# A change to a kernel

A Trainium2 kernel in raw Bass. Each change is traced through the code before it is run; then its result is given, and at the end why.

## The inputs

From the reference program:

~~~python
kernel_name = 'mk_gnn_preln_d1_gnn_r64_0878eb'
_drawn_inputs = setup_inputs
def setup_inputs(seed: int=0):
    np.random.seed(seed)
    _w = jnp.asarray
    def _rec_inputs():
        import jax
        import jax.numpy as jnp
        _gk = jax.random.key(seed)
        x = -0.000202 + 1 * jax.random.normal(jax.random.fold_in(_gk, 1), (100000, 64), jnp.float32)
        src = jax.random.randint(jax.random.fold_in(_gk, 2), (25000,), 0, 100000, jnp.int32)
        dst = jax.random.randint(jax.random.fold_in(_gk, 3), (25000,), 0, 100000, jnp.int32)
        _o = jnp.argsort(dst, stable=True)
        src = src[_o]
        dst = dst[_o]
        edge_attr_32 = 0.000189758 + 1.00013 * jax.random.normal(jax.random.fold_in(_gk, 11), (25000, 32), jnp.float32)
        return (x, src, dst, edge_attr_32)
    x, src, dst, edge_attr_32 = _rec_inputs()
    def _L0_gnn_setup():
        import jax, jax.numpy as jnp
        import numpy as np
        N_NODES = 100000
        N_EDGES = 25000
        NODE_F = 64
        EDGE_F = 32
        BN_EPS = 1e-05
        key = jax.random.key(seed)
        ks = jax.random.split(key, 8)
        in_dim = 2 * NODE_F + EDGE_F
        scale = 1.0 / np.sqrt(in_dim)
        return {'node_attrs': jax.random.normal(ks[0], (N_NODES, NODE_F), jnp.float32), 'edge_index': jax.random.randint(ks[1], (2, N_EDGES), 0, N_NODES, jnp.int64), 'edge_attrs': jax.random.normal(ks[2], (N_EDGES, EDGE_F), jnp.float32), 'W_f': jax.random.normal(ks[3], (in_dim, NODE_F), jnp.float32) * scale, 'b_f': jnp.zeros((NODE_F,), jnp.float32), 'W_s': jax.random.normal(ks[4], (in_dim, NODE_F), jnp.float32) * scale, 'b_s': jnp.zeros((NODE_F,), jnp.float32), 'gamma': jnp.ones((NODE_F,), jnp.float32), 'beta': jnp.zeros((NODE_F,), jnp.float32)}
    _L0_gnn_all = _L0_gnn_setup()
    _L0_gnn_in = {k: v for k, v in _L0_gnn_all.items() if k in ('W_f', 'b_f', 'W_s', 'b_s', 'gamma', 'beta')}
    del _L0_gnn_all
    return {'x': x, 'src': src, 'dst': dst, 'edge_attr_32': edge_attr_32, 'L0_gnn_W_f': _L0_gnn_in['W_f'], 'L0_gnn_b_f': _L0_gnn_in['b_f'], 'L0_gnn_W_s': _L0_gnn_in['W_s'], 'L0_gnn_b_s': _L0_gnn_in['b_s'], 'L0_gnn_gamma': _L0_gnn_in['gamma'], 'L0_gnn_beta': _L0_gnn_in['beta']}
def setup_inputs(seed=0):
    import zlib
    import numpy as np
    out = dict(_drawn_inputs(seed))
    spreads = {'L0_gnn_b_f': (0.0, 0.8),
     'L0_gnn_b_s': (0.0, 0.8),
     'L0_gnn_gamma': (1.0, 0.2),
     'L0_gnn_beta': (0.0, 0.1)}
    factors = {}
    for name, (base, spread) in spreads.items():
        noise = np.random.default_rng([zlib.crc32(name.encode()), seed]).standard_normal(out[name].shape)
        drawn = base * np.exp(spread * noise) if base else spread * noise
        out[name] = jnp.asarray(drawn.astype(out[name].dtype))
    for name, factor in factors.items():
        out[name] = (out[name] * factor).astype(out[name].dtype)
    return out
~~~

## The kernel

This version passes the check below. Parts that the changes do not touch are left out, as marked.

~~~python
from contextlib import ExitStack
import concourse.bass as bass
from concourse import mybir
F32 = mybir.dt.float32
BF16 = mybir.dt.bfloat16
I32 = mybir.dt.int32
ALU = mybir.AluOpType
ACT = mybir.ActivationFunctionType
AX = mybir.AxisListType
P = 128
NODES, EDGES, F, EF = 100000, 25000, 64, 32
EPS = 1e-5
TILES = 4
GATHERED = 2 * TILES
BULK = 16
ROWS = GATHERED + BULK
E_COLS = EDGES // P
E_REST = EDGES - P * E_COLS
ALL_TILES = E_COLS + 1
GROUPS = ALL_TILES // TILES
LAST = GROUPS - 1
N_ROWS = NODES // P
N_REST = NODES - P * N_ROWS
LAST_ROWS = N_ROWS - BULK * LAST
UNROLL = 6
ITERS = LAST // UNROLL
SKEW = 4
STEPS = GROUPS + SKEW
SLOTS = 3
G_SLOTS = 6
SPILL = 19
KEPT_ROWS = (GROUPS - SPILL) * BULK
ACC_FIRST = 8
CATCH_UP = (24, 32, 40)
ZERO_PARTS = 16
ZERO_EARLY = 5
DUMP = (TILES + 1) * P
# ... lines 38 to 40 left out
S_BLK = 32
K_BLK = 32
BLOCKS = [(r, min(S_BLK, SPILL * BULK - r)) for r in range(0, SPILL * BULK, S_BLK)]
SPILLED_BLOCKS = len(BLOCKS)
BLOCKS += [(r, min(K_BLK, N_ROWS - r)) for r in range(SPILL * BULK, N_ROWS, K_BLK)]
NB = len(BLOCKS)
M_BUFS = 9
SQ_ROWS = 20
SQ_BANKS = (4, 5, 6)
Y_ROWS = 32
BANK_ROWS = 8
PSUM_BANKS = 8
Y_FIRST = 4
Y_BLOCK = 12
Y_AHEAD = 3
WHOLE_SHIFTS = 4
TAIL_ROWS = 13
TAIL_SQ = 5
SPLIT = 3
class Group:
    def __init__(self, it, off):
        self.it, self.off = it, off
    def back(self, n):
        return Group(self.it, self.off - n)
    @property
    def known(self):
        return isinstance(self.it, int)
    @property
    def n(self):
        return self.it * UNROLL + self.off
    def slot(self, ring):
        return self.off % ring
    def uses(self, ring):
        return self.it * (UNROLL // ring) + self.off // ring
    def exists(self):
        return not self.known or 0 <= self.n < GROUPS
    def nodes(self):
        return not self.known or SKEW <= self.n < STEPS
    @property
    def first_row(self):
        return 0 if self.exists() else GATHERED
    @property
    def end_row(self):
        return ROWS if self.nodes() else GATHERED
def wait_group(eng, sem, g, per=1):
    if not g.known or g.n >= 0:
        eng.wait_ge(sem, per * (g.n + 1) if per > 1 else g.n + 1)
def in_steps(g):
    return not g.known or 0 <= g.n < STEPS
def run_groups(eng, step, extra):
    for u in range(UNROLL):
        step(Group(0, u))
    with eng.Fori(1, ITERS) as it:
        for u in range(UNROLL):
            step(Group(it, u))
    for u in range(GROUPS - LAST + extra):
        step(Group(ITERS, u))
def build(nc, x, src, dst, ea, w_f, b_f, w_s, b_s, gamma, beta, out, msgs, y_spill):
    x_rows = x[0:P * N_ROWS, :].rearrange("(p r) f -> p r f", p=P)
    ea_tiles = ea[0:P * E_COLS, :].rearrange("(p t) f -> p t f", p=P)
    m_rows = msgs[0:P * N_ROWS, :].rearrange("(p r) f -> p r f", p=P)
    out_rows = out[0:P * N_ROWS, :].rearrange("(p r) f -> p r f", p=P)
    with ExitStack() as outer:
        def sem(name):
            return outer.enter_context(nc.semaphore(name))
        def keep(name, shape, dt=F32):
            return outer.enter_context(nc.sbuf_tensor(name, shape, dt))
        y_kept = keep("y_kept", [P, KEPT_ROWS, F])
        ones = keep("ones", [P, P])
        ident = keep("ident", [P, P])
# ... lines 111 to 117 left out
def stage_one(nc, sem, x, src, dst, ea, w_f, b_f, w_s, b_s, msgs, y_spill,
              x_rows, ea_tiles, m_rows, y_kept, ones, ident, eps_col, one_col, msg_sum):
    with ExitStack() as ctx:
        def sb(name, shape, dt=F32):
            return ctx.enter_context(nc.sbuf_tensor(name, shape, dt))
        def ps(name, shape):
            return ctx.enter_context(nc.psum_tensor(name, shape, F32))
# ... lines 125 to 222 left out
        X_LAST, EA_LAST = 2, 3
# ... lines 224 to 267 left out
            def load(g):
                if g.nodes():
                    load_nodes(g)
                if g.exists():
                    load_edges(g)
# ... lines 273 to 302 left out
        def _(pool):
            pool.sem_inc(slots_free, UNROLL - 1)
            pool.memset(ident[:, :], 0.0).then_inc(masks_set, 1)
            pool.memset(upto[:, :], 1.0).then_inc(masks_set, 1)
            pool.wait_ge(masks_set, 2)
            pool.affine_select(out=ident[:, :], in_=ident[:, :], compare_op=ALU.not_equal, fill=1.0,
                               base=0, pattern=[[-1, P]], channel_multiplier=1).then_inc(masks_made, 1)
            pool.affine_select(out=upto[:, :], in_=upto[:, :], compare_op=ALU.is_ge, fill=0.0,
                               base=0, pattern=[[-1, P]], channel_multiplier=1).then_inc(masks_made, 1)
            def gather(n, tiles):
                if n >= G_SLOTS:
                    pool.wait_ge(centred, n - G_SLOTS + 1)
                for j in tiles:
                    for c in range(2):
                        pool.indirect_dma_start(
                            xg[:, n % G_SLOTS, 2 * j + c, :], None, x,
                            bass.IndirectOffsetOnAxis(ap=ids[:, c, n * TILES + j:n * TILES + j + 1], axis=0),
                        ).then_inc(gathered[n % G_SLOTS], 16)
            def accumulate(n):
                pool.wait_ge(comb_copied, n + 1)
                pool.wait_ge(target_done, n + 1)
                if n:
                    pool.wait_ge(accumulated, 16 * TILES * n)
                pool.sem_inc(slots_free, 1)
                for j in range(TILES):
                    pool.indirect_dma_start(
                        msgs, bass.IndirectOffsetOnAxis(ap=target[:, n % UNROLL, j:j + 1], axis=0),
                        comb[:, n % UNROLL, j, :], None, compute_op=ALU.add,
                    ).then_inc(accumulated, 16)
            pool.wait_ge(ids_main, 32)
            behind = 0
            for n in range(GROUPS):
                if n == LAST:
                    pool.wait_ge(ids_rest, 64)
                gather(n, range(0, TILES // 2))
                if n in CATCH_UP:
                    accumulate(behind)
                    behind += 1
                gather(n, range(TILES // 2, TILES))
                if n == ACC_FIRST:
                    pool.wait_ge(table_zeroed, 16 * (ZERO_PARTS + 2))
                if n >= ACC_FIRST:
                    accumulate(behind)
                    behind += 1
            for n in range(behind, GROUPS):
                accumulate(n)
            pool.wait_ge(accumulated, 16 * ALL_TILES)
# ... lines 350 to 383 left out
            def stage_sources(g):
                wait_group(dve, target_done, g.back(UNROLL))
                dve.tensor_copy(own_b[:, g.slot(UNROLL), :, :], src_b[:, :, bass.ds(g.n * TILES, TILES)])
                dve.tensor_copy(own[:, g.slot(UNROLL), :],
                                src_f[:, bass.ds(g.n * TILES, TILES)]).then_inc(own_staged, 1)
            def less_mean(g, rows, x_of):
                n = rows.stop - rows.start
                return dve.scalar_tensor_tensor(
                    out=xc[:, g.slot(2), rows, :], in0=row_sum[:, rows].unsqueeze(2).to_broadcast([P, n, F]),
                    scalar=-1.0 / F, in1=x_of, op0=ALU.mult, op1=ALU.add)
# ... lines 394 to 404 left out
            def centre_edges(g):
                slot, rows = g.slot(G_SLOTS), slice(0, GATHERED)
                dve.wait_ge(gathered[slot], 16 * GATHERED * g.uses(G_SLOTS) + 16 * GATHERED)
                wait_group(dve, centred, g.back(1))
                dve.tensor_reduce(row_sum[:, rows], xg[:, slot, :, :], AX.X, ALU.add).then_inc(edges_summed, 1)
                wait_group(dve, edges_summed, g)
                wait_group(dve, z_turned, g.back(2))
                less_mean(g, rows, xg[:, slot, :, :]).then_inc(centred, 1)
            def sum_squares(g):
                wait_group(dve, squared, g)
                wait_group(dve, lnv_done, g.back(1))
                rows = slice(g.first_row, g.end_row)
                dve.tensor_reduce(row_ssq[:, rows], sq[:, rows, :], AX.X, ALU.add).then_inc(ssq_done, 1)
            def count_not_later(g, b):
                if b == 0:
                    wait_group(dve, src_spread, g)
                    wait_group(dve, later_done, g.back(1))
                ins = dve.scalar_tensor_tensor(
                    out=not_later[:, b, :], in0=ps_src[:, b, :], scalar=own[:, g.slot(UNROLL), b:b + 1],
                    in1=upto[:, :], op0=ALU.is_equal, op1=ALU.mult, accum_out=no_later[:, b:b + 1])
                if b == TILES - 1:
                    ins.then_inc(not_later_done, 1)
# ... lines 427 to 441 left out
            def softplus(g):
                wait_group(dve, spl_done, g)
                wait_group(dve, msg_done, g.back(1))
                wait_group(dve, gate_done, g.back(1))
                dve.scalar_tensor_tensor(out=soft[:, :, :], in0=ps_v[g.slot(2)][:, :, :], scalar=0.0, in1=spl[:, :, :],
                                         op0=ALU.max, op1=ALU.add).then_inc(soft_done, 1)
            def normalise(g):
                wait_group(dve, rstd_done, g)
                rows = slice(g.first_row, g.end_row)
                h = xc[:, g.slot(2), rows, :]
                dve.scalar_tensor_tensor(out=h, in0=h, scalar=0.0,
                                         in1=row_rstd[:, rows].unsqueeze(2)
                                         .to_broadcast([P, g.end_row - g.first_row, F]),
                                         op0=ALU.max, op1=ALU.mult).then_inc(h_done, 1)
# ... lines 456 to 472 left out
            def message(g):
                wait_group(dve, gate_done, g)
                wait_group(dve, comb_done, g.back(1))
                dve.tensor_tensor(msg[:, :, :], gate[:, :, :], soft[:, :, F:2 * F], ALU.mult).then_inc(msg_done, 1)
# ... lines 477 to 547 left out
            def square(g):
                wait_group(act, centred, g)
                wait_group(act, ssq_done, g.back(1))
                rows = slice(g.first_row, g.end_row)
                act.activation(sq[:, rows, :], xc[:, g.slot(2), rows, :], ACT.Square).then_inc(squared, 1)
            def rstd(g):
                wait_group(act, ssq_done, g)
                wait_group(act, rstd_done, g.back(1))
                rows = slice(g.first_row, g.end_row)
                act.activation(row_lnv[:, rows], row_ssq[:, rows], ACT.Ln, bias=eps_col[:, 0:1],
                               scale=1.0 / F).then_inc(lnv_done, 1)
                wait_group(act, lnv_done, g)
                wait_group(act, h_done, g.back(1))
                act.activation(row_rstd[:, rows], row_lnv[:, rows], ACT.Exp, scale=-0.5).then_inc(rstd_done, 1)
            def gates(g):
                wait_group(act, soft_done, g)
                wait_group(act, msg_done, g.back(1))
                act.activation(gate[:, :, :], soft[:, :, 0:F], ACT.Exp, scale=-1.0).then_inc(gate_done, 1)
            def copy_turned(g):
                wait_group(act, ea_turned, g)
                wait_group(act, v_done, g.back(1))
                act.activation(ea_t[:, :], ps_e, ACT.Copy).then_inc(ea_copied, 1)
                wait_group(act, z_turned, g)
                act.activation(z_t[:, :, :], ps_z[:, :, :], ACT.Copy).then_inc(z_copied, 1)
            def softplus_log(g):
                wait_group(act, v_done, g)
                wait_group(act, soft_done, g.back(1))
                act.activation(spl[:, :, :], ps_v[g.slot(2)][:, :, :], ACT.Abs).then_inc(spl_steps, 1)
                act.wait_ge(spl_steps, 2 * g.n + 1)
                act.activation(spl[:, :, :], spl[:, :, :], ACT.Exp, scale=-1.0).then_inc(spl_steps, 1)
                act.wait_ge(spl_steps, 2 * g.n + 2)
                act.activation(spl[:, :, :], spl[:, :, :], ACT.Ln, bias=one_col[:, 0:1]).then_inc(spl_done, 1)
# ... lines 580 to 592 left out
            def copy_comb(g):
                wait_group(act, comb_done, g)
                wait_group(act, slots_free, g)
                act.activation(comb[:, g.slot(UNROLL), :, :], ps_c, ACT.Copy).then_inc(comb_copied, 1)
            def spill(g):
                wait_group(act, y_done, g)
                row = (g.n - SKEW) * BULK
                act.dma_start(y_spill[:, bass.ds(row, BULK), :],
                              y_kept[:, bass.ds(row, BULK), :]).then_inc(spilled, 16)
# ... lines 602 to 631 left out
        def _(pe):
# ... lines 633 to 635 left out
            pe.matmul(ps_sum[:, :, :].rearrange("p t f -> p (t f)"), zeros[:, 0:P], zeros[:, 0:TILES * F], start=True, stop=True,
                      skip_group_check=True).then_inc(sum_started, 1)
            def turn_edges(g):
                extra = 16 * (EA_LAST - 1) if g.known and g.n == LAST else 0
                pe.wait_ge(ea_loaded[g.slot(SLOTS)], 16 * g.uses(SLOTS) + 16 + extra)
                wait_group(pe, ea_copied, g.back(1))
                wait_group(pe, comb_copied, g.back(2))
                pe.transpose(ps_e, eas[:, g.slot(SLOTS), :, :].rearrange("p t f -> p (t f)"),
                             ident[:, :]).then_inc(ea_turned, 1)
            def spread_sources(g):
                wait_group(pe, same_done, g.back(1))
                wait_group(pe, not_later_done, g.back(1))
                wait_group(pe, own_staged, g)
                for j in range(TILES):
                    for c in range(2):
                        ins = pe.matmul(ps_src[:, j, :], own_b[:, g.slot(UNROLL), c, j:j + 1].to_broadcast([P, P]),
                                        ident_b[:, :], start=(c == 0), stop=(c == 1))
                ins.then_inc(src_spread, 1)
            def turn_z(g):
                wait_group(pe, h_done, g)
                wait_group(pe, z_copied, g.back(1))
                for j in range(TILES):
                    ins = pe.transpose(ps_z[:, j, :],
                                       xc[:, g.slot(2), 2 * j:2 * j + 2, :].rearrange("p c f -> p (c f)"),
                                       ident[:, :])
                ins.then_inc(z_turned, 1)
# ... lines 662 to 688 left out
            def step(g):
                if g.back(3).exists():
                    combine(g.back(3))
                if g.back(1).exists():
                    turn_z(g.back(1))
                    turn_edges(g.back(1))
                    products(g.back(1))
                    spread_sources(g.back(1))
            run_groups(pe, step, 3)
def stage_two(nc, sem, msgs, y_spill, gamma, beta, out, m_rows, out_rows, y_kept, ones, ident, eps_col, msg_sum):
    with ExitStack() as ctx:
        def sb(name, shape, dt=F32):
            return ctx.enter_context(nc.sbuf_tensor(name, shape, dt))
        m_buf = sb("m_buf", [P, M_BUFS, max(n for _, n in BLOCKS), F])
        m_rest = sb("m_rest", [N_REST, F])
        sq_acc = sb("sq_acc", [P, BANK_ROWS, F])
        sq_row = sb("sq_row", [P, F])
        gam = sb("gam", [P, F])
        bet = sb("bet", [P, F])
        mean = sb("mean", [P, F])
        mean2 = sb("mean2", [P, F])
        var = sb("var", [P, F])
        lnv = sb("lnv", [P, F])
        scale = sb("scale", [P, F])
        shift = sb("shift", [P, F])
        part = sb("part", [P, SPLIT, F], BF16)
        left = sb("left", [P, SPLIT, F])
        own_part = sb("own_part", [P, SPLIT, F], BF16)
        shift_row = sb("shift_row", [P, F], BF16)
        ones_b = sb("ones_b", [SPLIT, P], BF16)
        gram_diag = sb("gram_diag", [P, 2, F])
        sq_tail = sb("sq_tail", [P, F])
        blank = sb("blank", [SPLIT, BANK_ROWS, F], BF16)
        ps_all = ctx.enter_context(nc.psum_tensor("ps_all", [P, 2 * Y_ROWS, F], F32))
        ps_sq = [ps_all[:, i * BANK_ROWS:(i + 1) * BANK_ROWS, :] for i in SQ_BANKS]
        last_bank = (PSUM_BANKS - 1) * BANK_ROWS
        ps_gram = ps_all[:, last_bank:last_bank + 2, :].rearrange("p r f -> p (r f)")
        ps_tot = ps_all[:, last_bank + 2, :]
        m_loaded = [sem(f"m_loaded{i}") for i in range(M_BUFS)]
        tail_loaded = sem("tail_loaded")
        rest_loaded = sem("rest_loaded")
        affine_loaded = sem("affine_loaded")
        y_loaded = [sem(f"y_loaded{i}") for i in range(SPILLED_BLOCKS)]
        rows_squared = sem("rows_squared")
        acc_cleared = sem("acc_cleared")
        rows_added = sem("rows_added")
        acc_reduced = sem("acc_reduced")
        tail_reduced = sem("tail_reduced")
        blank_set = sem("blank_set")
        banks_blank = sem("banks_blank")
        block_crossed = sem("block_crossed")
        diag_taken = sem("diag_taken")
        total_ready = sem("total_ready")
# ... lines 742 to 744 left out
        chain = sem("chain")
        shift_ready = sem("shift_ready")
        split_steps = sem("split_steps")
        split_done = sem("split_done")
        scaled = sem("scaled")
        y_copied = sem("y_copied")
        y_summed = sem("y_summed")
        added = sem("added")
        rest_done = sem("rest_done")
        stored = [sem(f"stored{i}") for i in range(M_BUFS)]
        rest_stored = sem("rest_stored")
        tail_at = BLOCKS[-1][1] - TAIL_ROWS
        def pieces(b):
            n = BLOCKS[b][1]
            if b == NB - 1:
                return [(0, tail_at, BANK_ROWS), (tail_at, TAIL_ROWS, TAIL_SQ)]
            return [(0, n, n * SQ_ROWS // S_BLK)]
        chunks = [(b, r, min(BANK_ROWS, r0 + q - r)) for b in range(NB) for r0, _, q in pieces(b)
                  for r in range(r0, r0 + q, BANK_ROWS)]
        def chunks_of(b):
            return len([c for c in chunks if c[0] <= b])
        held = list(range(NB - M_BUFS, NB))
        order = held + list(range(SPILLED_BLOCKS, NB - M_BUFS)) + list(range(SPILLED_BLOCKS))
        assert len(order) == NB
        rest_row = (LAST - SPILL) * BULK + LAST_ROWS
        def buf_of(i):
            return order[i] % M_BUFS if i < M_BUFS else order[i % M_BUFS] % M_BUFS
        def loads_of(i):
            b = buf_of(i)
            return len([k for k in range(NB) if k % M_BUFS == b]) + len(
                [k for k in range(M_BUFS, i + 1) if buf_of(k) == b])
        def stores_of(i):
            return len([k for k, _, _ in y_parts if k <= i and buf_of(k) == buf_of(i)])
        def y_of(b):
            n = BLOCKS[b][1]
            r0 = BLOCKS[b if b >= SPILLED_BLOCKS else order[takes[b]]][0] - SPILL * BULK
            return y_kept[:, r0:r0 + n, :]
# ... lines 782 to 785 left out
        y_loads = sorted(takes, key=lambda b: takes[b])
        def part_rows(i):
            return {0: BANK_ROWS, 1: Y_ROWS // 2, NB - 2: BANK_ROWS, NB - 1: BANK_ROWS}.get(i, Y_ROWS)
        y_parts = [(i, r, min(part_rows(i), BLOCKS[b][1] - r)) for i, b in enumerate(order)
                   for r in range(0, BLOCKS[b][1], part_rows(i))]
        def sums_of(i):
            return len([k for k, _, _ in y_parts if k <= i])
        bank_of = []
        for _, _, n in y_parts:
            bank_of.append(sum((m + BANK_ROWS - 1) // BANK_ROWS for _, _, m in y_parts[:len(bank_of)]) % PSUM_BANKS)
            assert bank_of[-1] * BANK_ROWS + n <= PSUM_BANKS * BANK_ROWS
        def banks(k):
            return set(range(bank_of[k], bank_of[k] + (y_parts[k][2] + BANK_ROWS - 1) // BANK_ROWS))
        def ps_y(k):
            return ps_all[:, bank_of[k] * BANK_ROWS:bank_of[k] * BANK_ROWS + y_parts[k][2], :]
        def held_by(k):
            return max([j + 1 for j in range(k) if banks(j) & banks(k)], default=0)
        block = ctx.enter_context(nc.Block())
        @block.sync
        def _(sp):
            for b, (r0, _) in enumerate(BLOCKS):
                if b >= M_BUFS:
                    sp.wait_ge(rows_squared, chunks_of(b - M_BUFS))
                    sp.wait_ge(block_crossed, b - M_BUFS + 1)
                for r, n, _ in pieces(b):
                    sp.dma_start(m_buf[:, b % M_BUFS, r:r + n, :], m_rows[:, r0 + r:r0 + r + n, :]
                                 ).then_inc(tail_loaded if r else m_loaded[b % M_BUFS], 16)
            def load_y(b):
                r0, n = BLOCKS[b]
                sp.wait_ge(y_copied, sums_of(takes[b]))
                sp.dma_start(y_of(b), y_spill[:, r0:r0 + n, :]).then_inc(y_loaded[b], 16)
            for b in y_loads[:Y_AHEAD]:
                load_y(b)
            for i in range(M_BUFS, NB):
                r0, n = BLOCKS[order[i]]
                sp.wait_ge(stored[buf_of(i)], 16 * stores_of(i - M_BUFS))
                sp.dma_start(m_buf[:, buf_of(i), 0:n, :], m_rows[:, r0:r0 + n, :]).then_inc(m_loaded[buf_of(i)], 16)
                for b in y_loads[Y_AHEAD + i - M_BUFS:Y_AHEAD + i - M_BUFS + 1]:
                    load_y(b)
        @block.scalar
        def _(act):
            act.dma_start(m_rest[:, :], msgs[P * N_ROWS:NODES, :]).then_inc(rest_loaded, 16)
            for to, row in ((gam, gamma), (bet, beta)):
                act.dma_start(to[:, :], row.rearrange("(a f) -> a f", a=1).to_broadcast([P, F])
                              ).then_inc(affine_loaded, 16)
            def copy_y(k):
                i, r, n = y_parts[k]
                if order[i] < SPILLED_BLOCKS:
                    act.wait_ge(y_loaded[order[i]], 16)
                act.activation(ps_y(k), y_of(order[i])[:, r:r + n, :], ACT.Copy).then_inc(y_copied, 1)
            act.wait_ge(banks_blank, 1)
            for k, (b, r, n) in enumerate(chunks):
                if k >= len(ps_sq):
                    act.wait_ge(rows_added, k - len(ps_sq) + 1)
                act.wait_ge(m_loaded[b % M_BUFS], 16 * (b // M_BUFS + 1))
                if b == NB - 1 and r >= tail_at:
                    act.wait_ge(tail_loaded, 16)
                act.activation(ps_sq[k % len(ps_sq)][:, 0:n, :], m_buf[:, b % M_BUFS, r:r + n, :], ACT.Square
                               ).then_inc(rows_squared, 1)
                if k + 1 == chunks_of(b) and Y_BLOCK <= b < Y_BLOCK + Y_FIRST:
                    copy_y(b - Y_BLOCK)
            act.wait_ge(var_ready, 1)
            act.activation(lnv[:, :], var[:, :], ACT.Ln, bias=eps_col[:, 0:1]).then_inc(ln_ready, 1)
            act.wait_ge(ln_ready, 1)
            act.activation(var[:, :], lnv[:, :], ACT.Exp, scale=-0.5).then_inc(rstd_ready, 1)
            copied = Y_FIRST
            for k in range(-1, len(y_parts)):
                if k >= 0:
                    i, r, n = y_parts[k]
                    r0 = BLOCKS[order[i]][0] + r
                    act.wait_ge(added, k + 1)
                    act.dma_start(out_rows[:, r0:r0 + n, :], m_buf[:, buf_of(i), r:r + n, :]
                                  ).then_inc(stored[buf_of(i)], 16)
                while copied < len(y_parts) and held_by(copied) <= k + 1:
                    if max(banks(copied)) == PSUM_BANKS - 1 and not held_by(copied):
                        act.wait_ge(banks_blank, 2)
                    copy_y(copied)
                    copied += 1
            act.wait_ge(rest_done, 3)
            act.dma_start(out[P * N_ROWS:NODES, :], m_rest[:, :]).then_inc(rest_stored, 16)
            for k in range(M_BUFS):
                last = max(i for i in range(NB) if buf_of(i) == k)
                act.wait_ge(stored[k], 16 * stores_of(last))
            act.wait_ge(rest_stored, 16)
        @block.tensor
        def _(pe):
            def clear(bank):
                return pe.matmul(ps_all[:, bank * BANK_ROWS:(bank + 1) * BANK_ROWS, :], ones_b[:, :], blank[:, :, :],
                                 start=True, stop=True, skip_group_check=True)
            def add_shift(k):
                _, _, n = y_parts[k]
                pe.wait_ge(y_copied, k + 1)
                for c in range(0, n, BANK_ROWS):
                    w = min(BANK_ROWS, n - c)
                    if k < WHOLE_SHIFTS:
                        ins = pe.matmul(ps_y(k)[:, c:c + w, :], ones[0:1, :],
                                        shift[0:1, :].unsqueeze(1).to_broadcast([1, w, F]),
                                        start=False, stop=True, skip_group_check=True)
                    else:
                        ins = pe.matmul(ps_y(k)[:, c:c + w, :], ones_b[:, :],
                                        shift_row[0:SPLIT, :].unsqueeze(1).to_broadcast([SPLIT, w, F]),
                                        start=False, stop=True, skip_group_check=True)
                ins.then_inc(y_summed, 1)
            def cross(rows, w, start):
                return pe.matmul(ps_gram[0:w, 0:w], rows, rows, start=start, stop=True, skip_group_check=True)
            pe.wait_ge(blank_set, 1)
            for bank in range(PSUM_BANKS - 1):
                ins = clear(bank)
            ins.then_inc(banks_blank, 1)
            begun = False
            for b in range(NB):
                pe.wait_ge(m_loaded[b % M_BUFS], 16 * (b // M_BUFS + 1))
                for r0, n, q in pieces(b):
                    if r0:
                        pe.wait_ge(tail_loaded, 16)
                    for r in range(r0 + q, r0 + n, 2):
                        w = min(2, r0 + n - r)
                        ins = cross(m_buf[:, b % M_BUFS, r:r + w, :].rearrange("p r f -> p (r f)"), w * F, not begun)
                        begun = True
                ins.then_inc(block_crossed, 1)
                if b == M_BUFS:
                    pe.wait_ge(rest_loaded, 16)
                    cross(m_rest[:, :], F, False)
            pe.wait_ge(acc_reduced, 1)
            pe.wait_ge(tail_reduced, 1)
            pe.wait_ge(diag_taken, 1)
            pe.matmul(ps_tot, ones[:, :], sq_row[:, :], start=True, stop=False)
            pe.matmul(ps_tot, ones[:, :], sq_tail[:, :], start=False, stop=False)
            for c in range(2):
                ins = pe.matmul(ps_tot, ones[:, :], gram_diag[:, c, :], start=False, stop=(c == 1))
            ins.then_inc(total_ready, 1)
            pe.wait_ge(var_ready, 1)
            clear(PSUM_BANKS - 1).then_inc(banks_blank, 1)
            pe.wait_ge(shift_ready, 1)
            for k in range(len(y_parts)):
                if k == WHOLE_SHIFTS:
                    pe.wait_ge(split_done, 1)
                add_shift(k)
        @block.gpsimd
        def _(pool):
            pool.wait_ge(shift_ready, 1)
            for k in range(SPLIT):
                pool.tensor_copy(part[:, k, :], shift[:, :] if k == 0 else left[:, k, :]).then_inc(split_steps, 1)
                pool.wait_ge(split_steps, 1 + 2 * k)
                if k < SPLIT - 1:
                    pool.tensor_tensor(left[:, k + 1, :], shift[:, :] if k == 0 else left[:, k, :], part[:, k, :],
                                       ALU.subtract).then_inc(split_steps, 1)
                    pool.wait_ge(split_steps, 2 + 2 * k)
            for k in range(SPLIT):
                pool.tensor_scalar(own_part[:, k, :], part[:, k, :], ident[:, k:k + 1], None, ALU.mult
                                   ).then_inc(split_steps, 1)
            pool.wait_ge(split_steps, 3 * SPLIT - 1)
            pool.tensor_tensor(own_part[:, 0, :], own_part[:, 0, :], own_part[:, 1, :], ALU.add).then_inc(split_steps, 1)
            pool.wait_ge(split_steps, 3 * SPLIT)
            pool.tensor_tensor(shift_row[:, :], own_part[:, 0, :], own_part[:, 2, :], ALU.add).then_inc(split_done, 1)
        @block.vector
        def _(dve):
            dve.memset(blank[:, :, :], 0.0)
            dve.memset(ones_b[:, :], 1.0).then_inc(blank_set, 1)
            dve.memset(sq_acc[:, :, :], 0.0).then_inc(acc_cleared, 1)
            dve.tensor_scalar(mean[:, :], msg_sum[:, :], 1.0 / NODES, None, ALU.mult).then_inc(chain, 1)
            dve.wait_ge(chain, 1)
            dve.tensor_tensor(mean2[:, :], mean[:, :], mean[:, :], ALU.mult).then_inc(chain, 1)
            dve.wait_ge(acc_cleared, 1)
            last = len(chunks) - 1
            for k, (_, _, n) in enumerate(chunks[:last]):
                dve.wait_ge(rows_squared, k + 1)
                if k:
                    dve.wait_ge(rows_added, k)
                dve.tensor_tensor(sq_acc[:, 0:n, :], sq_acc[:, 0:n, :], ps_sq[k % len(ps_sq)][:, 0:n, :],
                                  ALU.add).then_inc(rows_added, 1)
            dve.wait_ge(rows_added, last)
            dve.tensor_reduce(sq_row[:, :], sq_acc[:, :, :].rearrange("p r f -> p f r"), AX.X,
                              ALU.add).then_inc(acc_reduced, 1)
            dve.wait_ge(rows_squared, last + 1)
            n = chunks[last][2]
            dve.tensor_reduce(sq_tail[:, :], ps_sq[last % len(ps_sq)][:, 0:n, :].rearrange("p r f -> p f r"), AX.X,
                              ALU.add).then_inc(tail_reduced, 1)
            dve.wait_ge(block_crossed, NB)
            dve.tensor_tensor(gram_diag[:, :, :].rearrange("p r f -> p (r f)"), ps_gram, ident[:, :],
                              ALU.mult).then_inc(diag_taken, 1)
            dve.wait_ge(chain, 2)
            dve.wait_ge(total_ready, 1)
            dve.scalar_tensor_tensor(out=var[:, :], in0=ps_tot, scalar=1.0 / NODES, in1=mean2[:, :],
                                     op0=ALU.mult, op1=ALU.subtract).then_inc(var_ready, 1)
            dve.wait_ge(rstd_ready, 1)
            dve.wait_ge(affine_loaded, 32)
            dve.tensor_tensor(scale[:, :], var[:, :], gam[:, :], ALU.mult).then_inc(chain, 1)
            dve.wait_ge(chain, 3)
            dve.tensor_tensor(mean2[:, :], mean[:, :], scale[:, :], ALU.mult).then_inc(chain, 1)
            dve.wait_ge(chain, 4)
            dve.tensor_tensor(shift[:, :], bet[:, :], mean2[:, :], ALU.subtract).then_inc(shift_ready, 1)
            for k, (i, r, n) in enumerate(y_parts):
                m = m_buf[:, buf_of(i), r:r + n, :]
                dve.wait_ge(m_loaded[buf_of(i)], 16 * loads_of(i))
                dve.tensor_tensor(m, m, scale[:, :].unsqueeze(1).to_broadcast([P, n, F]), ALU.mult).then_inc(scaled, 1)
                dve.wait_ge(scaled, k + 1)
                dve.wait_ge(y_summed, k + 1)
                dve.tensor_tensor(m, m, ps_y(k), ALU.add).then_inc(added, 1)
            dve.tensor_tensor(m_rest[:, :], m_rest[:, :], scale[0:N_REST, :], ALU.mult).then_inc(rest_done, 1)
            dve.wait_ge(rest_done, 1)
            dve.tensor_tensor(m_rest[:, :], m_rest[:, :], y_kept[0:N_REST, rest_row, :], ALU.add).then_inc(rest_done, 1)
            dve.wait_ge(rest_done, 2)
            dve.tensor_tensor(m_rest[:, :], m_rest[:, :], shift[0:N_REST, :], ALU.add).then_inc(rest_done, 1)
_INS = ["x", "src", "dst", "edge_attr_32", "L0_gnn_W_f", "L0_gnn_b_f", "L0_gnn_W_s", "L0_gnn_b_s",
        "L0_gnn_gamma", "L0_gnn_beta"]
def kernel(**inputs):
# ... lines 993 to 997 left out
    for name in _INS:
        a = _np.ascontiguousarray(inputs[name])
        arrays[f"in_{name}_dram"] = a
        args.append(nc.dram_tensor(f"in_{name}_dram", a.shape, mybir.dt.from_np(a.dtype), kind="ExternalInput").ap())
    out = nc.dram_tensor("out_dram", (NODES, F), F32, kind="ExternalOutput").ap()
    msgs = nc.dram_tensor("msgs_dram", (NODES + DUMP, F), F32, kind="Internal").ap()
    y_spill = nc.dram_tensor("y_spill_dram", (P, SPILL * BULK, F), F32, kind="Internal").ap()
# ... lines 1005 to 1008 left out
~~~

## The check

Each version is built for the chip and then run in the instruction-level simulator with its race detector on. The run must end, and the outputs must be finite and agree with the reference within bounds. A version can fail by a data race, a semaphore race, a deadlock, NaN or inf, wrong values, a read of memory that it has not written, or a refusal by the build. The simulator fills memory that was never written with NaN and refuses most reads of bytes that still belong to an earlier tile.

## Change 1, to the kernel above

~~~diff
--- before.py
+++ after.py
@@ -53,9 +53,8 @@
 Y_FIRST = 4
 Y_BLOCK = 12
 Y_AHEAD = 3
-WHOLE_SHIFTS = 4
-TAIL_ROWS = 13
-TAIL_SQ = 5
+BETA_PARTS = Y_FIRST
+LAST_PIECES = ((0, 16, 8), (16, 8, 0), (24, 5, 5))
 SPLIT = 3
 class Group:
     def __init__(self, it, off):
@@ -700,6 +699,7 @@
         def sb(name, shape, dt=F32):
             return ctx.enter_context(nc.sbuf_tensor(name, shape, dt))
         m_buf = sb("m_buf", [P, M_BUFS, max(n for _, n in BLOCKS), F])
+        m_last = sb("m_last", [P, BLOCKS[-1][1], F])
         m_rest = sb("m_rest", [N_REST, F])
         sq_acc = sb("sq_acc", [P, BANK_ROWS, F])
         sq_row = sb("sq_row", [P, F])
@@ -712,20 +712,20 @@
         scale = sb("scale", [P, F])
         shift = sb("shift", [P, F])
         part = sb("part", [P, SPLIT, F], BF16)
-        left = sb("left", [P, SPLIT, F])
+        left = sq_acc[:, 0:SPLIT, :]
         own_part = sb("own_part", [P, SPLIT, F], BF16)
         shift_row = sb("shift_row", [P, F], BF16)
         ones_b = sb("ones_b", [SPLIT, P], BF16)
         gram_diag = sb("gram_diag", [P, 2, F])
         sq_tail = sb("sq_tail", [P, F])
-        blank = sb("blank", [SPLIT, BANK_ROWS, F], BF16)
+        blank = sb("blank", [SPLIT, F], BF16)
         ps_all = ctx.enter_context(nc.psum_tensor("ps_all", [P, 2 * Y_ROWS, F], F32))
         ps_sq = [ps_all[:, i * BANK_ROWS:(i + 1) * BANK_ROWS, :] for i in SQ_BANKS]
         last_bank = (PSUM_BANKS - 1) * BANK_ROWS
         ps_gram = ps_all[:, last_bank:last_bank + 2, :].rearrange("p r f -> p (r f)")
         ps_tot = ps_all[:, last_bank + 2, :]
         m_loaded = [sem(f"m_loaded{i}") for i in range(M_BUFS)]
-        tail_loaded = sem("tail_loaded")
+        last_loaded = [sem(f"last_loaded{i}") for i in range(len(LAST_PIECES))]
         rest_loaded = sem("rest_loaded")
         affine_loaded = sem("affine_loaded")
         y_loaded = [sem(f"y_loaded{i}") for i in range(SPILLED_BLOCKS)]
@@ -746,33 +746,50 @@
         shift_ready = sem("shift_ready")
         split_steps = sem("split_steps")
         split_done = sem("split_done")
+        mean_taken = sem("mean_taken")
+        scale_ready = sem("scale_ready")
         scaled = sem("scaled")
         y_copied = sem("y_copied")
         y_summed = sem("y_summed")
         added = sem("added")
         rest_done = sem("rest_done")
-        stored = [sem(f"stored{i}") for i in range(M_BUFS)]
+        stored = [sem(f"stored{i}") for i in range(M_BUFS + 1)]
         rest_stored = sem("rest_stored")
-        tail_at = BLOCKS[-1][1] - TAIL_ROWS
+        assert sum(n for _, n, _ in LAST_PIECES) == BLOCKS[-1][1]
         def pieces(b):
             n = BLOCKS[b][1]
             if b == NB - 1:
-                return [(0, tail_at, BANK_ROWS), (tail_at, TAIL_ROWS, TAIL_SQ)]
+                return list(LAST_PIECES)
             return [(0, n, n * SQ_ROWS // S_BLK)]
-        chunks = [(b, r, min(BANK_ROWS, r0 + q - r)) for b in range(NB) for r0, _, q in pieces(b)
+        def wait_piece(eng, b, j):
+            if b == NB - 1:
+                eng.wait_ge(last_loaded[j], 16)
+            else:
+                eng.wait_ge(m_loaded[b % M_BUFS], 16 * (b // M_BUFS + 1))
+        def m_scan(b, r, n):
+            return m_last[:, r:r + n, :] if b == NB - 1 else m_buf[:, b % M_BUFS, r:r + n, :]
+        chunks = [(b, r, min(BANK_ROWS, r0 + q - r), j) for b in range(NB) for j, (r0, _, q) in enumerate(pieces(b))
                   for r in range(r0, r0 + q, BANK_ROWS)]
         def chunks_of(b):
             return len([c for c in chunks if c[0] <= b])
-        held = list(range(NB - M_BUFS, NB))
-        order = held + list(range(SPILLED_BLOCKS, NB - M_BUFS)) + list(range(SPILLED_BLOCKS))
+        held = list(range(NB - 1 - M_BUFS, NB - 1))
+        order = held + [NB - 1] + list(range(SPILLED_BLOCKS, NB - 1 - M_BUFS)) + list(range(SPILLED_BLOCKS))
         assert len(order) == NB
         rest_row = (LAST - SPILL) * BULK + LAST_ROWS
+        in_ring = [i for i in range(NB) if order[i] != NB - 1]
         def buf_of(i):
-            return order[i] % M_BUFS if i < M_BUFS else order[i % M_BUFS] % M_BUFS
-        def loads_of(i):
-            b = buf_of(i)
-            return len([k for k in range(NB) if k % M_BUFS == b]) + len(
-                [k for k in range(M_BUFS, i + 1) if buf_of(k) == b])
+            return M_BUFS if order[i] == NB - 1 else held[in_ring.index(i) % M_BUFS] % M_BUFS
+        def m_out(i, r, n):
+            return m_last[:, r:r + n, :] if order[i] == NB - 1 else m_buf[:, buf_of(i), r:r + n, :]
+        def wait_m(eng, i):
+            if order[i] == NB - 1:
+                for loaded in last_loaded:
+                    eng.wait_ge(loaded, 16)
+            else:
+                b = buf_of(i)
+                loads = len([k for k in range(NB - 1) if k % M_BUFS == b]) + len(
+                    [k for k in in_ring[M_BUFS:] if k <= i and buf_of(k) == b])
+                eng.wait_ge(m_loaded[b], 16 * loads)
         def stores_of(i):
             return len([k for k, _, _ in y_parts if k <= i and buf_of(k) == buf_of(i)])
         def y_of(b):
@@ -804,23 +821,23 @@
         @block.sync
         def _(sp):
             for b, (r0, _) in enumerate(BLOCKS):
-                if b >= M_BUFS:
+                if M_BUFS <= b < NB - 1:
                     sp.wait_ge(rows_squared, chunks_of(b - M_BUFS))
                     sp.wait_ge(block_crossed, b - M_BUFS + 1)
-                for r, n, _ in pieces(b):
-                    sp.dma_start(m_buf[:, b % M_BUFS, r:r + n, :], m_rows[:, r0 + r:r0 + r + n, :]
-                                 ).then_inc(tail_loaded if r else m_loaded[b % M_BUFS], 16)
+                for j, (r, n, _) in enumerate(pieces(b)):
+                    sp.dma_start(m_scan(b, r, n), m_rows[:, r0 + r:r0 + r + n, :]
+                                 ).then_inc(last_loaded[j] if b == NB - 1 else m_loaded[b % M_BUFS], 16)
             def load_y(b):
                 r0, n = BLOCKS[b]
                 sp.wait_ge(y_copied, sums_of(takes[b]))
                 sp.dma_start(y_of(b), y_spill[:, r0:r0 + n, :]).then_inc(y_loaded[b], 16)
             for b in y_loads[:Y_AHEAD]:
                 load_y(b)
-            for i in range(M_BUFS, NB):
+            for k, i in enumerate(in_ring[M_BUFS:]):
                 r0, n = BLOCKS[order[i]]
-                sp.wait_ge(stored[buf_of(i)], 16 * stores_of(i - M_BUFS))
+                sp.wait_ge(stored[buf_of(i)], 16 * stores_of(in_ring[k]))
                 sp.dma_start(m_buf[:, buf_of(i), 0:n, :], m_rows[:, r0:r0 + n, :]).then_inc(m_loaded[buf_of(i)], 16)
-                for b in y_loads[Y_AHEAD + i - M_BUFS:Y_AHEAD + i - M_BUFS + 1]:
+                for b in y_loads[Y_AHEAD + k:Y_AHEAD + k + 1]:
                     load_y(b)
         @block.scalar
         def _(act):
@@ -834,14 +851,11 @@
                     act.wait_ge(y_loaded[order[i]], 16)
                 act.activation(ps_y(k), y_of(order[i])[:, r:r + n, :], ACT.Copy).then_inc(y_copied, 1)
             act.wait_ge(banks_blank, 1)
-            for k, (b, r, n) in enumerate(chunks):
+            for k, (b, r, n, j) in enumerate(chunks):
                 if k >= len(ps_sq):
                     act.wait_ge(rows_added, k - len(ps_sq) + 1)
-                act.wait_ge(m_loaded[b % M_BUFS], 16 * (b // M_BUFS + 1))
-                if b == NB - 1 and r >= tail_at:
-                    act.wait_ge(tail_loaded, 16)
-                act.activation(ps_sq[k % len(ps_sq)][:, 0:n, :], m_buf[:, b % M_BUFS, r:r + n, :], ACT.Square
-                               ).then_inc(rows_squared, 1)
+                wait_piece(act, b, j)
+                act.activation(ps_sq[k % len(ps_sq)][:, 0:n, :], m_scan(b, r, n), ACT.Square).then_inc(rows_squared, 1)
                 if k + 1 == chunks_of(b) and Y_BLOCK <= b < Y_BLOCK + Y_FIRST:
                     copy_y(b - Y_BLOCK)
             act.wait_ge(var_ready, 1)
@@ -854,8 +868,7 @@
                     i, r, n = y_parts[k]
                     r0 = BLOCKS[order[i]][0] + r
                     act.wait_ge(added, k + 1)
-                    act.dma_start(out_rows[:, r0:r0 + n, :], m_buf[:, buf_of(i), r:r + n, :]
-                                  ).then_inc(stored[buf_of(i)], 16)
+                    act.dma_start(out_rows[:, r0:r0 + n, :], m_out(i, r, n)).then_inc(stored[buf_of(i)], 16)
                 while copied < len(y_parts) and held_by(copied) <= k + 1:
                     if max(banks(copied)) == PSUM_BANKS - 1 and not held_by(copied):
                         act.wait_ge(banks_blank, 2)
@@ -863,28 +876,23 @@
                     copied += 1
             act.wait_ge(rest_done, 3)
             act.dma_start(out[P * N_ROWS:NODES, :], m_rest[:, :]).then_inc(rest_stored, 16)
-            for k in range(M_BUFS):
+            for k in range(M_BUFS + 1):
                 last = max(i for i in range(NB) if buf_of(i) == k)
                 act.wait_ge(stored[k], 16 * stores_of(last))
             act.wait_ge(rest_stored, 16)
         @block.tensor
         def _(pe):
             def clear(bank):
-                return pe.matmul(ps_all[:, bank * BANK_ROWS:(bank + 1) * BANK_ROWS, :], ones_b[:, :], blank[:, :, :],
+                return pe.matmul(ps_all[:, bank * BANK_ROWS:(bank + 1) * BANK_ROWS, :], ones_b[:, :],
+                                 blank[:, :].unsqueeze(1).to_broadcast([SPLIT, BANK_ROWS, F]),
                                  start=True, stop=True, skip_group_check=True)
-            def add_shift(k):
+            def add_row(k, weights, row):
                 _, _, n = y_parts[k]
                 pe.wait_ge(y_copied, k + 1)
                 for c in range(0, n, BANK_ROWS):
                     w = min(BANK_ROWS, n - c)
-                    if k < WHOLE_SHIFTS:
-                        ins = pe.matmul(ps_y(k)[:, c:c + w, :], ones[0:1, :],
-                                        shift[0:1, :].unsqueeze(1).to_broadcast([1, w, F]),
-                                        start=False, stop=True, skip_group_check=True)
-                    else:
-                        ins = pe.matmul(ps_y(k)[:, c:c + w, :], ones_b[:, :],
-                                        shift_row[0:SPLIT, :].unsqueeze(1).to_broadcast([SPLIT, w, F]),
-                                        start=False, stop=True, skip_group_check=True)
+                    ins = pe.matmul(ps_y(k)[:, c:c + w, :], weights, row.unsqueeze(1).to_broadcast([row.shape[0], w, F]),
+                                    start=False, stop=True, skip_group_check=True)
                 ins.then_inc(y_summed, 1)
             def cross(rows, w, start):
                 return pe.matmul(ps_gram[0:w, 0:w], rows, rows, start=start, stop=True, skip_group_check=True)
@@ -894,33 +902,32 @@
             ins.then_inc(banks_blank, 1)
             begun = False
             for b in range(NB):
-                pe.wait_ge(m_loaded[b % M_BUFS], 16 * (b // M_BUFS + 1))
-                for r0, n, q in pieces(b):
-                    if r0:
-                        pe.wait_ge(tail_loaded, 16)
+                for j, (r0, n, q) in enumerate(pieces(b)):
+                    if q < n:
+                        wait_piece(pe, b, j)
                     for r in range(r0 + q, r0 + n, 2):
                         w = min(2, r0 + n - r)
-                        ins = cross(m_buf[:, b % M_BUFS, r:r + w, :].rearrange("p r f -> p (r f)"), w * F, not begun)
+                        ins = cross(m_scan(b, r, w).rearrange("p r f -> p (r f)"), w * F, not begun)
                         begun = True
                 ins.then_inc(block_crossed, 1)
+                if Y_BLOCK < b <= Y_BLOCK + BETA_PARTS:
+                    pe.wait_ge(affine_loaded, 32)
+                    add_row(b - Y_BLOCK - 1, ones[0:1, :], bet[0:1, :])
                 if b == M_BUFS:
                     pe.wait_ge(rest_loaded, 16)
                     cross(m_rest[:, :], F, False)
             pe.wait_ge(acc_reduced, 1)
+            pe.matmul(ps_tot, ones[:, :], sq_row[:, :], start=True, stop=False)
+            pe.wait_ge(diag_taken, 1)
+            for c in range(2):
+                pe.matmul(ps_tot, ones[:, :], gram_diag[:, c, :], start=False, stop=False)
             pe.wait_ge(tail_reduced, 1)
-            pe.wait_ge(diag_taken, 1)
-            pe.matmul(ps_tot, ones[:, :], sq_row[:, :], start=True, stop=False)
-            pe.matmul(ps_tot, ones[:, :], sq_tail[:, :], start=False, stop=False)
-            for c in range(2):
-                ins = pe.matmul(ps_tot, ones[:, :], gram_diag[:, c, :], start=False, stop=(c == 1))
-            ins.then_inc(total_ready, 1)
+            pe.matmul(ps_tot, ones[:, :], sq_tail[:, :], start=False, stop=True).then_inc(total_ready, 1)
             pe.wait_ge(var_ready, 1)
             clear(PSUM_BANKS - 1).then_inc(banks_blank, 1)
-            pe.wait_ge(shift_ready, 1)
-            for k in range(len(y_parts)):
-                if k == WHOLE_SHIFTS:
-                    pe.wait_ge(split_done, 1)
-                add_shift(k)
+            pe.wait_ge(split_done, 1)
+            for k in range(BETA_PARTS, len(y_parts)):
+                add_row(k, ones_b[:, :], shift_row[0:SPLIT, :])
         @block.gpsimd
         def _(pool):
             pool.wait_ge(shift_ready, 1)
@@ -940,45 +947,56 @@
             pool.tensor_tensor(shift_row[:, :], own_part[:, 0, :], own_part[:, 2, :], ALU.add).then_inc(split_done, 1)
         @block.vector
         def _(dve):
-            dve.memset(blank[:, :, :], 0.0)
+            dve.memset(blank[:, :], 0.0)
             dve.memset(ones_b[:, :], 1.0).then_inc(blank_set, 1)
             dve.memset(sq_acc[:, :, :], 0.0).then_inc(acc_cleared, 1)
             dve.tensor_scalar(mean[:, :], msg_sum[:, :], 1.0 / NODES, None, ALU.mult).then_inc(chain, 1)
             dve.wait_ge(chain, 1)
             dve.tensor_tensor(mean2[:, :], mean[:, :], mean[:, :], ALU.mult).then_inc(chain, 1)
             dve.wait_ge(acc_cleared, 1)
+            def take_mean(k):
+                i, r, n = y_parts[k]
+                m = m_out(i, r, n)
+                dve.wait_ge(rows_squared, chunks_of(order[i]))
+                dve.wait_ge(block_crossed, order[i] + 1)
+                dve.tensor_tensor(m, m, mean[:, :].unsqueeze(1).to_broadcast([P, n, F]), ALU.subtract
+                                  ).then_inc(mean_taken, 1)
             last = len(chunks) - 1
-            for k, (_, _, n) in enumerate(chunks[:last]):
+            for k, (b, _, n, _) in enumerate(chunks[:last]):
                 dve.wait_ge(rows_squared, k + 1)
                 if k:
                     dve.wait_ge(rows_added, k)
                 dve.tensor_tensor(sq_acc[:, 0:n, :], sq_acc[:, 0:n, :], ps_sq[k % len(ps_sq)][:, 0:n, :],
                                   ALU.add).then_inc(rows_added, 1)
+                if k + 1 == chunks_of(b) and order[0] + 2 <= b < order[0] + 2 + BETA_PARTS:
+                    take_mean(b - order[0] - 2)
             dve.wait_ge(rows_added, last)
             dve.tensor_reduce(sq_row[:, :], sq_acc[:, :, :].rearrange("p r f -> p f r"), AX.X,
                               ALU.add).then_inc(acc_reduced, 1)
+            dve.wait_ge(block_crossed, NB)
+            dve.tensor_tensor(gram_diag[:, :, :].rearrange("p r f -> p (r f)"), ps_gram, ident[:, :],
+                              ALU.mult).then_inc(diag_taken, 1)
             dve.wait_ge(rows_squared, last + 1)
             n = chunks[last][2]
             dve.tensor_reduce(sq_tail[:, :], ps_sq[last % len(ps_sq)][:, 0:n, :].rearrange("p r f -> p f r"), AX.X,
                               ALU.add).then_inc(tail_reduced, 1)
-            dve.wait_ge(block_crossed, NB)
-            dve.tensor_tensor(gram_diag[:, :, :].rearrange("p r f -> p (r f)"), ps_gram, ident[:, :],
-                              ALU.mult).then_inc(diag_taken, 1)
             dve.wait_ge(chain, 2)
             dve.wait_ge(total_ready, 1)
             dve.scalar_tensor_tensor(out=var[:, :], in0=ps_tot, scalar=1.0 / NODES, in1=mean2[:, :],
                                      op0=ALU.mult, op1=ALU.subtract).then_inc(var_ready, 1)
             dve.wait_ge(rstd_ready, 1)
             dve.wait_ge(affine_loaded, 32)
-            dve.tensor_tensor(scale[:, :], var[:, :], gam[:, :], ALU.mult).then_inc(chain, 1)
-            dve.wait_ge(chain, 3)
+            dve.tensor_tensor(scale[:, :], var[:, :], gam[:, :], ALU.mult).then_inc(scale_ready, 1)
+            dve.wait_ge(scale_ready, 1)
             dve.tensor_tensor(mean2[:, :], mean[:, :], scale[:, :], ALU.mult).then_inc(chain, 1)
-            dve.wait_ge(chain, 4)
-            dve.tensor_tensor(shift[:, :], bet[:, :], mean2[:, :], ALU.subtract).then_inc(shift_ready, 1)
+            dve.wait_ge(mean_taken, BETA_PARTS)
             for k, (i, r, n) in enumerate(y_parts):
-                m = m_buf[:, buf_of(i), r:r + n, :]
-                dve.wait_ge(m_loaded[buf_of(i)], 16 * loads_of(i))
+                m = m_out(i, r, n)
+                wait_m(dve, i)
                 dve.tensor_tensor(m, m, scale[:, :].unsqueeze(1).to_broadcast([P, n, F]), ALU.mult).then_inc(scaled, 1)
+                if k == 0:
+                    dve.wait_ge(chain, 3)
+                    dve.tensor_tensor(shift[:, :], bet[:, :], mean2[:, :], ALU.subtract).then_inc(shift_ready, 1)
                 dve.wait_ge(scaled, k + 1)
                 dve.wait_ge(y_summed, k + 1)
                 dve.tensor_tensor(m, m, ps_y(k), ALU.add).then_inc(added, 1)
~~~

### Trace

1. The diff in order.
- Constants: `BETA_PARTS = 4`, `LAST_PIECES` replaces the two tail constants; `WHOLE_SHIFTS` goes.
- SBUF: `m_last` added, `left` becomes a view of `sq_acc`, `blank` shrinks to `[SPLIT, F]`.
- Semaphores: `last_loaded[3]`, `mean_taken`, `scale_ready`, and one more `stored`; `tail_loaded` goes.
- Indexing: `pieces`, `chunks` (with a piece number), `held`, `order`, `in_ring`, `buf_of`, `wait_m`, `m_out`.
- SP: the last block loads into `m_last` with no ring wait; later loads walk `in_ring`.
- ACT: squares read `m_scan`, stores read `m_out`.
- PE: `clear` broadcasts `blank`; beta is added in the scan to `ps_y(0..3)`; the `ps_tot` matmuls and their waits are reordered.
- DVE: `take_mean` in the scan; the `gram_diag` product moves before the tail reduce; `shift` is made inside the output loop.

2. Numbers. GROUPS = 49, N_ROWS = 781, SPILL*BULK = 304. Ten spilled blocks (the last has 16 rows), then 477 rows as 14 blocks of 32 and one of 29: NB = 25. `LAST_PIECES` sums to 16+8+5 = 29, so the assert holds.

3. Does SBUF still fit? Per partition: `y_kept` 122880, `m_buf` 73728, `m_last` 7424, `sq_acc` 2048, `gram_diag` 512. Eight [P,F] constants (`gam` to `shift`) take 2048. `sq_row`, `sq_tail`, `m_rest` and `ones_b` take 1024. `part` and `own_part` take 768; `shift_row` and `blank` take 256. That is 210688. Outer `ones` and `ident` add 1024, `msg_sum` 256 and two columns 8: 211976. The Trainium skill's SBUF page gives 224 KiB less 16 KiB of scratch, about 208 KiB. About 1 KiB remains; the exact outer shapes are in left-out lines of `build`.

4. Is `left` over `sq_acc` safe? Pool writes `left[:, 1]` after `shift_ready`. The reader of `sq_acc` increments `acc_reduced`, PE waits on it before `total_ready`, and DVE waits on that before `shift_ready`. Ordered.

5. Last block. Chunks are (24, 0, 8, 0) and (24, 24, 5, 2). PE crosses rows 8..15 after `last_loaded[0]` and 16..23 after `last_loaded[1]`. Piece 2 has q = n, so PE neither waits nor reads. Each of 29 rows counts once, and `sq_tail` reads n = 5 rows.

6. Order. `held` = 15..23, then 24, 10..14, 0..9. `y_parts` begins with four 8-row parts of block 15, slot 15 % 9 = 6. Block 24 used to overwrite slot 6, but now lands in `m_last`, so block 15 stays. `in_ring[9]` is position 10, slot 6, whose load waits `stored[6]` >= 64: four stores. `wait_m` for position 0 asks 32 (blocks 6 and 15), for position 10 asks 48. These counts close. The assignment `takes` sits in left-out lines; how it treats the 29-row block, now at position 9, cannot be traced.

7. `take_mean(0..3)` runs at the last chunks of blocks 17..20. It waits `rows_squared` through block 15 and `block_crossed` >= 16, so both readers of slot 6 are done. `mean` was completed under `dve.wait_ge(chain, 1)`. Can the wait cycle? PE needs `y_copied` >= 2 before crossing block 15, which ACT gives at block 13, and DVE has already served those chunks. No cycle.

8. Beta in the scan. ACT copies parts 0..3 into banks 0..3 at blocks 12..15; PE adds `bet` after blocks 13..16, having waited `affine_loaded` 32 and `y_copied` k+1. `clear` left the has_written bits set there, so `start=False` adds. Squares use banks 4..6. The result for these parts is (m - mean)*scale + y + beta, the same value as m*scale + y + shift.

9. Output loop. `chain` reaches 3 through the second `mean2`; `shift` follows at k = 0. Does part 0 wait for something later? `y_summed` >= 1 came from the scan. Part 4 needs `split_done`, which Pool produces from the `shift_ready` given at k = 0. No deadlock.

10. PSUM around the totals. `ps_gram` is rows 56..57 of `ps_all` and `ps_tot` is row 58. A bank holds 8 rows of 256 bytes, so both lie in bank 7: bytes 0..511 and 512..767, on all 128 partitions. Formerly PE waited `acc_reduced`, `tail_reduced` and `diag_taken` before its first `ps_tot` matmul. Now it runs `pe.wait_ge(acc_reduced, 1)` and then `pe.matmul(ps_tot, ones[:, :], sq_row[:, :], start=True, stop=False)`, with `pe.wait_ge(diag_taken, 1)` only afterwards.

11. What does DVE do then? After the `tensor_reduce` that increments `acc_reduced`, it passes `dve.wait_ge(block_crossed, NB)`. PE incremented that to 25 before reaching its own `acc_reduced` wait. Next comes the `tensor_tensor` reading `ps_gram`, bank 7. Nothing orders that read against the PE write to bank 7: `acc_reduced` precedes both, and `diag_taken` follows the read but is awaited after the write. Both instructions are released by nearly the same event.

12. Do disjoint bytes save it? The Trainium skill's PSUM page says a TensorE write and a VectorE read of one bank and quadrant at once raise `PSUM_COLLISION`, even at disjoint columns, and that guarding must go by bank × quadrant. The bytes differ but the bank and all four quadrants coincide. `start=True` also clears the bank's bits but not its data, so the gram values themselves remain; the defect is the concurrent bank access.

13. The rest of that sequence. The two `gram_diag` matmuls follow `diag_taken`. The DVE tail reduce reads a bank among 4..6, apart from PE's bank 7. `sq_tail` is used after `tail_reduced`, and `var` reads `ps_tot` after `total_ready`. `clear(7)` waits `var_ready`. Only the first `ps_tot` matmul is unguarded.

14. Weighing. Values, counts and waits close elsewhere; the narrow SBUF margin and the unseen `takes` are lesser risks. The bank 7 pair is unordered on every schedule and falls almost together in time. The expected first failure is a race report for a PSUM bank conflict between PE's `ps_tot` matmul and DVE's read of `ps_gram`.

Verdict before the run: it fails with a data race (chance of passing: 14 in 100).

### Result

The version failed with a data race.

~~~text
PsumBankConflict: PSUM bank conflict (core 0): PE WRITE(ps_all) and the earlier DVE READ(ps_all) both use PSUM bank 7, partitions 0-31, and nothing orders them: the earlier instruction is DVE instruction #1202 and engine PE is only synchronized with DVE instructions through #1201.
Prior Instruction I-6602 : DVE TensorTensor wait:S[block_crossed]>=25 out=[dt.float32@gram_diag_set:[[128, 128], [1, 128]]] in=[dt.float32@ps_all_set+3584:[[4096, 128], [1, 128]], dt.float32@ident_set:[[128, 128], [1, 128]]] op=AluOpType.mult  update:S[diag_taken]++1
Current Instruction I-6211 :  PE Matmult wait:S[acc_reduced]>=1 out=[dt.float32@ps_all_set+3712:[[4096, 128], [1, 64]]] in=[dt.float32@sq_row_set:[[64, 128], [1, 64]], dt.float32@ones_set:[[128, 128], [1, 128]]] start_tensor_calc=True stop_tensor_calc=False tile_size=(128, 128) tile_position=(0, 0) 
~~~

## Trying a fix

Steps 10 and 11 found it. PE instruction I-6211, waiting only `acc_reduced` >= 1, writes `ps_tot` at offset 3712; DVE instruction I-6602 (#1202) reads `ps_gram` at 3584 in bank 7. The PE write is to follow `diag_taken`, which that read increments.

~~~diff
--- before.py
+++ after.py
@@ -918,6 +918,6 @@
                     cross(m_rest[:, :], F, False)
             pe.wait_ge(acc_reduced, 1)
+            pe.wait_ge(diag_taken, 1)
             pe.matmul(ps_tot, ones[:, :], sq_row[:, :], start=True, stop=False)
-            pe.wait_ge(diag_taken, 1)
             for c in range(2):
                 pe.matmul(ps_tot, ones[:, :], gram_diag[:, c, :], start=False, stop=False)
~~~

The first `ps_tot` write now follows DVE's read of bank 7. DVE reaches that read after `block_crossed` 25, which PE has already given, so no cycle forms; the tail reduce and its separate wait stay as changed. No count or allocation moves. The main remaining risk is the unseen `takes`: block 24 now stands at position 9, and a 32-row reload over its 29 kept rows would overwrite `rest_row` 477. Chance of passing: 84 in 100.

The patched version passed the check.

The run confirms the order and the unchanged counts; the patched version was not run on a chip. The patch cures the fault. It gives up the overlap of the `sq_row` matmul with DVE's gram product, but all three earlier matmuls still precede PE's wait for `tail_reduced`. `ps_tot` in a free square bank would also do, given another `clear` that ends before ACT copies into that bank. `takes` rests on left-out lines, as the forecast says.

## Why change 1 failed

The deciding rule is in the Trainium skill's PSUM page: two engines may not access one bank × quadrant at once, disjoint columns included. The earlier kernel was protected because `diag_taken` was awaited before the first `ps_tot` matmul.

On a chip, the page reports `PSUM_COLLISION`, status 1004 and mostly wrong data for colliding readers, so it is exposed whenever the two overlap. Both are released by nearly the same event, so overlap is likely; not run on a chip.

The trace in hindsight. The trace's forecast was right, and by the true cause. Steps 10 to 12 decided it, and they hold. Recounting gives NB = 25, 211976 bytes against about 208 KiB, `stored[6]` at 64, and `wait_m` values of 32 and 48, as written. Step 3's outer shapes and step 6's `takes` rested on left-out lines. The patched version, which differs from the failing one only in the place of one wait, settles both for this check, along with the beta and mean rewrite of steps 7 to 9. It keeps the roughly 1 KiB margin, and the build accepts it.

To carry over. When a wait is moved below an instruction that reads or writes PSUM, check every other engine's pending access to the same PSUM bank and quadrants, even at disjoint columns, not just the operands that the instruction reads.
